# A change to a kernel

A Trainium2 kernel in raw Bass. Each change is traced through the code before it is run; then its result is given, and at the end why.

## The inputs

From the reference program:

~~~python
kernel_name = 'mk_conv_seq_d4_conv_nchw16_30ab2a'
~~~

The reference program's inputs, by name, type and shape:

~~~text
x: float32 [4, 16, 512, 512]
L0_conv_pos_w: float32 [16, 1, 3, 3]
L0_conv_pos_b: float32 [16]
L0_conv_alpha1: float32 [1, 1, 16]
L0_conv_beta1: float32 [1, 1, 16]
L0_conv_color1: float32 [16, 16]
L0_conv_qkv_w: float32 [48, 16]
L0_conv_qkv_b: float32 [48]
L0_conv_proj_w: float32 [16, 16]
L0_conv_proj_b: float32 [16]
L0_conv_alpha2: float32 [1, 1, 16]
L0_conv_beta2: float32 [1, 1, 16]
L0_conv_color2: float32 [16, 16]
L0_conv_fc1_w: float32 [64, 16]
L0_conv_fc1_b: float32 [64]
L0_conv_fc2_w: float32 [16, 64]
L0_conv_fc2_b: float32 [16]
L1_conv_alpha_param: float32 []
L1_conv_beta_param: float32 []
L2_conv_w1: float32 [16, 16, 3, 3]
L2_conv_b1: float32 [16]
L2_conv_w2: float32 [16, 16, 3, 3]
L2_conv_b2: float32 [16]
L3_conv_w1: float32 [16, 16, 3, 3]
L3_conv_b1: float32 [16]
L3_conv_w2: float32 [16, 16, 3, 3]
L3_conv_b2: float32 [16]
~~~

## The kernel

This version passes the check below. Parts that the changes do not touch are left out, as marked.

~~~python
from contextlib import ExitStack
import concourse.bass as bass
from concourse import mybir
F32 = mybir.dt.float32
F32R = mybir.dt.float32r
ALU = mybir.AluOpType
ACT = mybir.ActivationFunctionType
AX = mybir.AxisListType
STEPS = 10
def attention_stage(nc, x, dst, wt, DST_PAD=2):
    P = 128
    B, C, HP, WP = x.shape
    H, W = HP - 2, WP - 2
    WS = 8
    N = WS * WS
    HEADS, HD = 2, C // 2
    WR = P // C
    WC = 8
    CW = WC * WS
    T = WC * N
    RG = WR // 2
    SROWS = WR * WS
    STRIPS, PAIRS = H // SROWS, W // (2 * CW)
    BODIES = B * STRIPS * PAIRS
    CHUNKS = 2 * BODIES
    with ExitStack() as ctx:
        def sb(n, shape):
            return ctx.enter_context(nc.sbuf_tensor("att_" + n, shape, F32))
        def sem(n):
            return ctx.enter_context(nc.semaphore("att_" + n))
# ... lines 31 to 47 left out
        xs = sb("xs", [P, 2, T])
# ... lines 49 to 67 left out
        w_in, setup, w_made, w_ready = sem("w_in"), sem("setup"), sem("w_made"), sem("w_ready")
        x_in, out_stored, conv_step = [sem("x_even"), sem("x_odd")], [sem("out_even"), sem("out_odd")], sem("conv_step")
        q_made, k_made, v_made = sem("q_made"), sem("k_made"), sem("v_made")
        q_split, k_split, v_split = sem("q_split"), sem("k_split"), sem("v_split")
        s_made = [sem(f"s_made{p}") for p in range(2)]
        max_done, sub_done, exp_done = (
            [sem(f"{n}{rg}") for rg in range(RG)] for n in ("max_done", "sub_done", "exp_done"))
        t_made, t_copied, o_done = sem("t_made"), sem("t_copied"), sem("o_done")
        den_made, ln_done, rec_made = sem("den_made"), sem("ln_done"), sem("rec_made")
        pv_made = [sem(f"pv_made{p}") for p in range(2)]
        f1_made, gelu_done = ([sem(f"{n}{p}") for p in range(2)] for n in ("f1_made", "gelu_done"))
        proj_made, x2_done, f2_made, y_done, row_copied = (
            sem(n) for n in ("proj_made", "x2_done", "f2_made", "y_done", "row_copied"))
# ... lines 81 to 85 left out
        def wait(eng, s, value):
            if not isinstance(value, int) or value > 0:
                eng.wait_ge(s, value)
# ... lines 89 to 97 left out
        def there(c):
            return not isinstance(c, int) or 0 <= c < CHUNKS
        def after(eng, *users):
            for s, c in users:
                if there(c):
# ... lines 103 to 106 left out
        def _(sp):
# ... lines 108 to 112 left out
            def load(i, par):
                b, s, c = place(i, 2 * PAIRS)
                wait(sp, conv_step, (i - 1) * STEPS_OF_CONV)
                for w in range(WR):
                    src = x[bass.ds(b, 1), :, bass.ds(s * SROWS + w * WS, WS + 2), bass.ds(c * CW, CW + 2)]
                    sp.dma_start(xin[w * C:(w + 1) * C, par, :, :], src.rearrange("a c r w -> (a c) r w")).then_inc(x_in[par], 16)
            def store(k, half):
                b, s, c = place(k, PAIRS)
                sp.wait_ge(row_copied, (k + 1) * 2)
                for w in range(WR):
                    to = dst[bass.ds(b, 1), :, bass.ds(s * SROWS + w * WS + DST_PAD, WS), bass.ds(c * (2 * CW), 2 * CW)]
                    sp.dma_start(to.rearrange("a c r w -> (a c) r w"),
                                 out_rows[w * C:(w + 1) * C, half, :, :]).then_inc(out_stored[half], 16)
            for i in range(7):
                load(i, i % 2)
            with sp.Fori(0, (BODIES - 4) // 2) as k:
                for half in range(2):
                    load(k * 4 + half * 2 + 7, 1)
                    store(k * 2 + half, half)
                    load(k * 4 + half * 2 + 8, 0)
            load(CHUNKS - 1, 1)
            for k in range(BODIES - 4, BODIES):
                store(k, k % 2)
# ... lines 136 to 138 left out
        def _(pe):
# ... lines 140 to 151 left out
            def scores(i, par, p):
                if not there(i):
# ... lines 154 to 168 left out
            def turn(i, rg, half):
                if not there(i):
# ... lines 171 to 177 left out
            def values(i, par, p):
                if not there(i):
# ... lines 180 to 191 left out
            def sums(i, par):
                if not there(i):
# ... lines 194 to 201 left out
            def fc1(i, par, p):
                if not there(i):
# ... lines 204 to 213 left out
            def query(i, par):
                if not there(i):
# ... lines 216 to 218 left out
                pe.matmul(ps_m[1], w_qkv[:, 0, :], xs[:, par, :], start=True, stop=True).then_inc(q_made, 1)
            def key(i, par):
                if not there(i):
                    return
                after(pe, (y_done, i - 3), (rec_made, i - 2), (k_split, i - 1))
                pe.matmul(ps_m[0], w_qkv[:, 1, :], xs[:, par, :], start=True, stop=True).then_inc(k_made, 1)
            def value(i, par):
                if not there(i):
                    return
                after(pe, (q_split, i + 1), (x2_done, i - 1))
                for w in range(WC):
                    for h in range(HEADS):
                        mm = pe.matmul(ps_mm[N * h:N * h + N, 1, w * N:(w + 1) * N], xs[:, par, w * N:(w + 1) * N],
# ... lines 232 to 234 left out
            def fc2(i, par):
                if not there(i):
# ... lines 237 to 244 left out
            def project(i):
                if not there(i):
# ... lines 247 to 275 left out
        def _(act):
            act.wait_ge(w_ready, 2)
            def move_t(i, par, rg, half):
                if not there(i):
# ... lines 280 to 287 left out
            def exps(i, rg):
                if not there(i):
# ... lines 290 to 293 left out
            def split_q(i, par):
                if not there(i):
# ... lines 296 to 298 left out
                for r in range(2):
                    last = act.activation(qx[:, par, :, r, :], ps_m[1].rearrange("p (w n) -> p w n", n=N),
                                          ACT.Identity, bias=q_bias[:, r:r + 1], scale=q_scale[:, r:r + 1])
                last.then_inc(q_split, 1)
            def split_k(i, par):
                if not there(i):
# ... lines 305 to 307 left out
                for h in range(HEADS):
                    last = act.activation(kx[:, par, h, :], ps_m[0], ACT.Identity, bias=k_bias[:, h:h + 1],
                                          scale=head_mask[:, h:h + 1])
                last.then_inc(k_split, 1)
            def split_v(i, par):
                if not there(i):
# ... lines 314 to 322 left out
            def reciprocals(i):
                if not there(i):
# ... lines 325 to 327 left out
                act.activation(rec[:, :], ps_m[0], ACT.Ln).then_inc(ln_done, 1)
                act.wait_ge(ln_done, i + 1)
                act.activation(rec[:, :], rec[:, :], ACT.Exp, scale=-1.0).then_inc(rec_made, 1)
            def gelu(i, par, p):
                if not there(i):
# ... lines 333 to 335 left out
                act.activation(hid[:, par, 2 * p:2 * p + 2].rearrange("p j t -> p (j t)"), ps_mm[:, :, :].rearrange("p j t -> p (j t)"),
                               ACT.Gelu, bias=b_fc1[:, 0:1]).then_inc(gelu_done[p], 1)
            def to_rows(i, turn4):
                if not there(i):
# ... lines 340 to 371 left out
        def _(dve):
# ... lines 373 to 379 left out
            dve.tensor_tensor(b_fc1[:, :], ps_mm[:, 0, 3:4], b_fc1_in, ALU.add)
            dve.tensor_tensor(b_qkv[:, :], ps_mm[:, 0, 0:3], b_qkv_in, ALU.add).then_inc(setup, 1)
# ... lines 382 to 385 left out
            dve.tensor_tensor(b_out[:, :], ps_mm[:, 0, 4:5], b_proj, ALU.add).then_inc(w_ready, 1)
            dve.wait_ge(w_ready, 2)
            def conv(i, par, steps):
                if not there(i):
                    return
                for st in steps:
                    dy, dx = TAPS[st] if st < len(TAPS) else (1, 1)
                    view = xin[:, par, dy:dy + WS, dx:dx + CW]
                    if st == 0:
                        wait(dve, conv_step, i * STEPS_OF_CONV)
                        dve.wait_ge(x_in[par], (i + (2 - par)) * (8 * WR))
                        dve.tensor_scalar(acc[:, :, :], view, pos_w[:, 4:5], pos_b, ALU.mult, ALU.add).then_inc(conv_step, 1)
                        continue
                    dve.wait_ge(conv_step, i * STEPS_OF_CONV + st)
                    if st < len(TAPS):
                        w = pos_w[:, 3 * dy + dx:3 * dy + dx + 1]
                        dve.scalar_tensor_tensor(out=acc[:, :, :], in0=view, scalar=w, in1=acc[:, :, :],
                                                 op0=ALU.mult, op1=ALU.add).then_inc(conv_step, 1)
                    else:
                        wait(dve, x2_done, i - 1)
                        windows = [a.rearrange("p y (w x) -> p w y x", x=WS) for a in (acc[:, :, :], view)]
                        dve.tensor_tensor(xs[:, par, :].rearrange("p (w y x) -> p w y x", y=WS, x=WS), *windows,
                                          ALU.add).then_inc(conv_step, 1)
            def top(i, rg):
                if not there(i):
# ... lines 411 to 414 left out
                if there(i - 1):
# ... lines 416 to 419 left out
            def divide(i):
                if not there(i):
# ... lines 422 to 427 left out
            def residual(i, par):
                if not there(i):
# ... lines 430 to 432 left out
                dve.scalar_tensor_tensor(out=x2[:, par, :], in0=ps_m[1], scalar=b_out[:, 0:1], in1=xs[:, par, :],
                                         op0=ALU.add, op1=ALU.add).then_inc(x2_done, 1)
            def finish(i, par):
                if not there(i):
# ... lines 437 to 439 left out
                dve.scalar_tensor_tensor(out=y_sb[:, :], in0=ps_m[0], scalar=b_fc2, in1=x2[:, par, :],
                                         op0=ALU.add, op1=ALU.add).then_inc(y_done, 1)
# ... lines 442 to 456 left out
def attention_weights(a):
    import numpy as np
    C, WR, HID = 16, 8, 64
# ... lines 460 to 470 left out
    row = (p // C) % 2
    head = (p // (C // 2)) % 2
    scale = (C // 2) ** -0.5
    vec = np.concatenate(
        [np.tile(a["pos_w"].reshape(C, 9), (WR, 1)), tile(a["pos_b"]), tile(a["alpha1"]), tile(a["beta1"]), tile(a["alpha2"]),
         tile(a["beta2"])] + [tile(a["qkv_b"][C * k:C * k + C]) for k in range(3)] +
# ... lines 477 to 480 left out
    return dict(
        color=np.stack([blocks(a["color1"]), blocks(a["color2"])], axis=1),
        qkv=np.stack([blocks(np.ascontiguousarray(qkv[C * k:C * k + C].T)) for k in range(3)], axis=1),
# ... lines 484 to 511 left out
def surface_stage(nc, x1, u10, mats, alpha_in, beta_in, STEPS):
    P = 128
    IMAGES, HP, W = x1.shape
    HALO = 2
    H = HP - 2 * HALO
    R = 64
    OWN = R - 2 * HALO
    KT = 4
# ... lines 520 to 522 left out
    HI = GI // 2
    GROUPS = IMAGES // GI
    UNITS = HI * KT + 1
    FIRST = HI // 2
    REST_UNIT = FIRST * KT
    TOTAL = GROUPS * STEPS * UNITS
    NM = mats.shape[1]
    EPS = 1e-6
    DT = 0.01
    TAPS = {
# ... lines 533 to 535 left out
        "B": [(-2, 6), (-1, 7), (1, 8), (2, 9)],
        "C": [(-2, 10), (-1, 11), (0, 12), (1, 11), (2, 10)],
# ... lines 538 to 543 left out
    LOW, HIGH = slice(0, R), slice(R, P)
    TILES = [(0, LOW, LOW), (0, HIGH, HIGH), (1, LOW, HIGH), (1, HIGH, LOW)]
    HALVES = [(0, slice(0, P), slice(0, P)), (1, LOW, HIGH), (1, HIGH, LOW)]
    def unit0(j):
        return j * KT + (1 if j >= FIRST else 0)
    with ExitStack() as ctx:
        def sb(name, shape, dt=F32):
            return ctx.enter_context(nc.sbuf_tensor(name, shape, dt))
        def sem(name):
            return ctx.enter_context(nc.semaphore(name))
        u = sb("surf_u", [P, UNITS, 2, W + 4])
# ... lines 555 to 560 left out
        bufs = {n: sb("surf_" + n, [P, 2, 2, W]) for n in
                ("Ac", "Bc", "Cc", "B2", "Ha", "Hc", "ds", "rK", "rH", "nK", "m")}
        pq = sb("surf_pq", [P, 2, 2, 2, W])
        p2q2 = sb("surf_p2q2", [P, 2, 2, 2, W])
        for i, n in enumerate("pq"):
            bufs[n + "c"] = pq[:, :, i]
            bufs[n + "2"] = p2q2[:, :, i]
        banks = [ctx.enter_context(nc.psum_tensor(f"surf_ps{i}", [P, 2, W], F32)) for i in range(4)]
        init_loaded, init_set, init_done = (sem(n) for n in ("init_loaded", "init_set", "init_done"))
        batches, moved, unit_ready, updated = sem("batches"), sem("moved"), sem("unit_ready"), sem("updated")
        made = {n: sem("made_" + n) for n in "pqABC"}
        copied = {n: sem("copied_" + n) for n in "pqABC"}
        clipped = {n: sem("clipped_" + n) for n in ("pq", "A", "B", "C")}
        squared = {n: sem("squared_" + n) for n in ("pq", "B")}
        g_sum, ac_done, numk, pq_done, t12_done, numh, u_added = (
            sem(n) for n in ("g_sum", "ac_done", "numk", "pq_done", "t12_done", "numh", "u_added"))
        den_squared, den_ln, g_ln, g_pow, pow_ln, rk_done, rh_done = (
            sem(n) for n in ("den_squared", "den_ln", "g_ln", "g_pow", "pow_ln", "rk_done", "rh_done"))
        sums_begun, taps_begun = sem("sums_begun"), sem("taps_begun")
        t1_done, t2_done, m_done = sem("t1_done"), sem("t2_done"), sem("m_done")
        k_made, k_clipped, h_scaled, h_clipped, s_done, s_clipped = (
            sem(n) for n in ("k_made", "k_clipped", "h_scaled", "h_clipped", "s_done", "s_clipped"))
        def here(unit):
            return not isinstance(unit, int) or 0 <= unit < TOTAL
        def wait(eng, s, value):
            if not isinstance(value, int) or value > 0:
                eng.wait_ge(s, value)
        def flat(ap):
            return ap.rearrange("p t w -> p (t w)")
        def buf(n, par):
            return flat(bufs[n][:, par])
# ... lines 592 to 597 left out
        def _(sp):
# ... lines 599 to 602 left out
            def landed(c):
                sp.wait_ge(moved, c)
                sp.sem_inc(batches, 1)
            def load_pair(g, j):
                for t in range(2):
                    img = g * GI + (j + t * HI)
                    for b in range(2 * KT):
                        sp.dma_start(u[R * (b % 2):R * (b % 2) + R, unit0(j) + b // 2, t, 2:W + 2],
                                     x1[bass.ds(img, 1), HALO + TOP[b]:HALO + TOP[b] + R, :].rearrange("a p w -> p (a w)")).then_inc(moved, 16)
            def load_rests(g):
                for t in range(2):
                    for j in range(HI):
                        img = g * GI + (j + t * HI)
                        sp.dma_start(u[j * BLOCK:(j + 1) * BLOCK, REST_UNIT, t, 2:W + 2],
                                     x1[bass.ds(img, 1), HALO + REST_TOP:HALO + REST_TOP + BLOCK, :].rearrange("a p w -> p (a w)")).then_inc(moved, 16)
            def store_pair(g, j):
                for t in range(2):
                    img = g * GI + (j + t * HI)
                    for b in range(2 * KT):
                        lo, hi = OWNED[b]
                        sp.dma_start(u10[bass.ds(img, 1), HALO + TOP[b] + lo:HALO + TOP[b] + hi, :].rearrange("a p w -> p (a w)"),
                                     u[R * (b % 2) + lo:R * (b % 2) + hi, unit0(j) + b // 2, t, 2:W + 2]).then_inc(moved, 16)
            def store_rests(g):
                for t in range(2):
                    for j in range(HI):
                        img = g * GI + (j + t * HI)
                        sp.dma_start(u10[bass.ds(img, 1), 2 * HALO + REST_TOP:2 * HALO + REST_TOP + REST, :].rearrange("a p w -> p (a w)"),
                                     u[j * BLOCK + HALO:(j + 1) * BLOCK - HALO, REST_UNIT, t, 2:W + 2]).then_inc(moved, 16)
# ... lines 631 to 652 left out
            for j in range(HI):
                if j == FIRST:
# ... lines 655 to 657 left out
                    sp.sem_inc(unit_ready, 1)
# ... lines 659 to 661 left out
                sp.sem_inc(unit_ready, KT)
# ... lines 663 to 665 left out
            def exchange(done, before):
# ... lines 667 to 675 left out
                sp.sem_inc(unit_ready, STEP_A - 1)
# ... lines 677 to 681 left out
                sp.sem_inc(unit_ready, UNITS - STEP_A + 1)
            def boundary(g, done, before, load):
                c = before
                for j in range(HI):
                    if j == FIRST:
# ... lines 687 to 690 left out
                        if load:
# ... lines 692 to 694 left out
                            sp.sem_inc(unit_ready, 1)
# ... lines 696 to 701 left out
                    if load:
# ... lines 703 to 705 left out
                        sp.sem_inc(unit_ready, KT)
            BD = 16 * (2 * (loads_pair * HI + rests) + 2 * HI)
            GROUP_MOVES = (STEPS - 1) * EX + BD
            if GROUPS > 1:
                with sp.Fori(0, GROUPS - 1) as g:
                    with sp.Fori(0, STEPS - 1) as s:
                        exchange(g * (STEPS * UNITS) + s * UNITS, g * GROUP_MOVES + s * EX + n0)
                    boundary(g, g * (STEPS * UNITS) + (STEPS - 1) * UNITS, g * GROUP_MOVES + ((STEPS - 1) * EX + n0), True)
            last = GROUPS - 1
            with sp.Fori(0, STEPS - 1) as s:
                exchange(s * UNITS + last * STEPS * UNITS, s * EX + (last * GROUP_MOVES + n0))
            boundary(last, last * STEPS * UNITS + (STEPS - 1) * UNITS, last * GROUP_MOVES + (STEPS - 1) * EX + n0, False)
        @block.tensor
        def _(pe):
            pe.wait_ge(init_loaded, 48)
            def unit(n, k, first):
                pe.wait_ge(unit_ready, n + 1)
                for name in ORDER:
                    taps, ps = TAPS[name], bank(name)
                    if name == "C":
                        pe.wait_ge(copied["p"], n + 1)
                    elif not first:
                        pe.wait_ge(copied["C" if name == "p" else name], n)
                    pe.sem_inc(taps_begun, 1)
                    for i, (off, mat) in enumerate(taps):
                        for t, rows, out in TILES:
                            mm = pe.matmul(ps[out, t, :], matf[rows, mat, :], u[rows, k, t, off + 2:off + 2 + W],
                                           start=(i == 0), stop=(i == len(taps) - 1))
                    mm.then_inc(made[name], 1)
            for k in range(UNITS):
                unit(k, k, k == 0)
            for k in range(UNITS, 5 * UNITS):
                unit(k, k % UNITS, False)
            with pe.Fori(5 * UNITS, TOTAL, 5 * UNITS) as n:
                for k in range(5 * UNITS):
                    unit(n + k, k % UNITS, False)
        @block.scalar
        def _(act):
            act.preload_act_table_set("natural_log_exp_and_others")
            def slot(n, par):
                o = 1 - par
                if here(n):
                    act.wait_ge(made["p"], n + 1)
                    wait(act, pq_done, n - 1)
                    act.activation(buf("pc", par), flat(bank("p")[:, :, :]), ACT.Copy).then_inc(copied["p"], 1)
                    act.wait_ge(made["A"], n + 1)
                    wait(act, t1_done, n - 1)
                    wait(act, ac_done, n - 1)
                    act.activation(buf("Ac", par), flat(bank("A")[:, :, :]), ACT.Copy).then_inc(copied["A"], 1)
                    act.wait_ge(made["q"], n + 1)
                    act.activation(buf("qc", par), flat(bank("q")[:, :, :]), ACT.Copy).then_inc(copied["q"], 1)
                if here(n - 3):
                    act.wait_ge(pow_ln, n - 2)
                    act.activation(buf("rH", o), buf("rH", o), ACT.Exp, scale=-1.0).then_inc(rh_done, 1)
                if here(n):
                    act.wait_ge(made["B"], n + 1)
                    wait(act, m_done, n - 1)
                    wait(act, squared["B"], n - 1)
                    act.activation(buf("Bc", par), flat(bank("B")[:, :, :]), ACT.Copy).then_inc(copied["B"], 1)
# ... lines 765 to 775 stand in the diff
                    act.activation(buf("Cc", par), flat(bank("C")[:, :, :]), ACT.Copy).then_inc(copied["C"], 1)
                if here(n - 2):
                    act.wait_ge(g_ln, n - 1)
                    act.activation(buf("rH", par), buf("rH", par), ACT.Exp, scale=1.5).then_inc(g_pow, 1)
                    act.wait_ge(den_ln, n - 1)
                    act.activation(buf("rK", par), buf("rK", par), ACT.Exp, scale=-1.0).then_inc(rk_done, 1)
                if here(n):
                    act.wait_ge(clipped["pq"], n + 1)
                    act.activation(both(p2q2, par), both(pq, par), ACT.Square).then_inc(squared["pq"], 1)
                if here(n - 1):
                    act.wait_ge(clipped["B"], n)
                    wait(act, k_made, n - 2)
                    act.activation(buf("B2", o), buf("Bc", o), ACT.Square).then_inc(squared["B"], 1)
                if here(n - 2):
                    act.wait_ge(g_pow, n - 1)
                    act.activation(buf("rH", par), buf("rH", par), ACT.Ln, bias=EPS, scale=2.0).then_inc(pow_ln, 1)
            for n in range(4):
                slot(n, n % 2)
            with act.Fori(4, TOTAL - 2, 2) as n:
                slot(n, 0)
                slot(n + 1, 1)
            for n in range(TOTAL - 2, TOTAL + 3):
                slot(n, n % 2)
        @block.gpsimd
        def _(pool):
# ... lines 801 to 839 stand in the diff
            for c in (0, W + 2):
                dve.memset(u[:, :, :, c:c + 2].rearrange("p k t w -> p (k t) w"), 0.0).then_inc(init_set, 1)
            dve.wait_ge(init_set, 2)
            dve.sem_inc(init_done, 1)
            dve.wait_ge(init_loaded, 48)
            dve.scalar_tensor_tensor(out=absab[:, :], in0=ab[:, :], scalar=-1.0, in1=ab[:, :], op0=ALU.mult, op1=ALU.max).then_inc(init_set, 1)
            dve.wait_ge(init_set, 3)
            CLIP = (10.0, -10.0, ALU.min, ALU.max)
            def slot(n, par):
                o = 1 - par
                if here(n):
                    dve.wait_ge(copied["A"], n + 1)
                    dve.tensor_scalar(buf("Ac", par), buf("Ac", par), *CLIP).then_inc(clipped["A"], 1)
                if here(n - 3):
                    dve.wait_ge(h_scaled, n - 2)
                    dve.tensor_scalar(buf("rH", o), buf("rH", o), clip_h[:, 0:1], clip_h[:, 1:2], ALU.min, ALU.max).then_inc(h_clipped, 1)
                if here(n):
                    dve.wait_ge(copied["p"], n + 1)
                    dve.wait_ge(copied["q"], n + 1)
                    dve.tensor_scalar(both(pq, par), both(pq, par), *CLIP).then_inc(clipped["pq"], 1)
                if here(n - 3):
                    dve.wait_ge(k_clipped, n - 2)
                    dve.wait_ge(h_clipped, n - 2)
                    wait(dve, u_added, (n - 4) * 48)
                    dve.scalar_tensor_tensor(out=buf("ds", o), in0=buf("nK", o), scalar=minus_alpha, in1=buf("rH", o),
                                             op0=ALU.mult, op1=ALU.add).then_inc(s_done, 1)
                if here(n - 1):
                    dve.wait_ge(clipped["A"], n)
                    dve.wait_ge(clipped["C"], n)
                    wait(dve, s_done, n - 2)
                    dve.scalar_tensor_tensor(out=buf("nK", o), in0=buf("Ac", o), scalar=-1.0, in1=buf("Cc", o),
                                             op0=ALU.mult, op1=ALU.mult).then_inc(ac_done, 1)
                    dve.wait_ge(pq_done, n)
                    dve.wait_ge(clipped["B"], n)
                    dve.tensor_tensor(buf("m", o), buf("m", o), buf("Bc", o), ALU.mult).then_inc(m_done, 1)
                if here(n):
                    dve.wait_ge(copied["C"], n + 1)
                    dve.tensor_scalar(buf("Cc", par), buf("Cc", par), *CLIP).then_inc(clipped["C"], 1)
                    dve.wait_ge(squared["pq"], n + 1)
                    dve.wait_ge(clipped["A"], n + 1)
                    wait(dve, t12_done, (n - 1) * 16)
                    dve.scalar_tensor_tensor(out=buf("Ha", par), in0=buf("q2", par), scalar=1.0, in1=buf("Ac", par),
                                             op0=ALU.add, op1=ALU.mult).then_inc(t1_done, 1)
                    dve.wait_ge(copied["B"], n + 1)
                    dve.tensor_scalar(buf("Bc", par), buf("Bc", par), *CLIP).then_inc(clipped["B"], 1)
                if here(n - 3):
                    dve.wait_ge(s_done, n - 2)
                    dve.tensor_scalar(buf("ds", o), buf("ds", o), DT, -DT, ALU.min, ALU.max).then_inc(s_clipped, 1)
                if here(n - 2):
                    dve.wait_ge(rk_done, n - 1)
                    dve.wait_ge(numk, (n - 1) * 16)
                    dve.tensor_tensor(buf("nK", par), buf("nK", par), buf("rK", par), ALU.mult).then_inc(k_made, 1)
                    dve.wait_ge(rh_done, n - 1)
                    dve.wait_ge(numh, (n - 1) * 16)
                    dve.scalar_tensor_tensor(out=buf("rH", par), in0=buf("Hc", par), scalar=beta, in1=buf("rH", par),
                                             op0=ALU.mult, op1=ALU.mult).then_inc(h_scaled, 1)
                if here(n - 4):
                    dve.wait_ge(u_added, (n - 3) * 48)
                    uv = u[:, bass.ds((n - 4) % UNITS, 1), :, 2:W + 2].rearrange("p a t w -> p (a t) w")
                    dve.tensor_scalar(uv[:, :, 0:W:W - 1], uv[:, :, 1:W - 1:W - 3], 1.0, None, ALU.mult).then_inc(updated, 1)
                if here(n):
                    dve.wait_ge(clipped["C"], n + 1)
                    wait(dve, h_scaled, n - 1)
                    dve.scalar_tensor_tensor(out=buf("Hc", par), in0=buf("p2", par), scalar=1.0, in1=buf("Cc", par),
                                             op0=ALU.add, op1=ALU.mult).then_inc(t2_done, 1)
                    dve.wait_ge(clipped["pq"], n + 1)
                    wait(dve, numh, (n - 1) * 16)
                    dve.scalar_tensor_tensor(out=buf("m", par), in0=buf("pc", par), scalar=-2.0, in1=buf("qc", par),
                                             op0=ALU.mult, op1=ALU.mult).then_inc(pq_done, 1)
                if here(n - 2):
                    dve.wait_ge(k_made, n - 1)
                    dve.tensor_scalar(buf("nK", par), buf("nK", par), 5.0, -5.0, ALU.min, ALU.max).then_inc(k_clipped, 1)
# ... lines 912 to 919 left out
            with dve.Fori(4, TOTAL - 2, 2) as n:
                slot(n, 0)
                slot(n + 1, 1)
            for n in range(TOTAL - 2, TOTAL + 4):
                slot(n, n % 2)
PAIRS_A_GROUP = 4
TAPS_X = 3
def conv_chain(nc, src, mix_with, dst, weights, bias, edge):
    P = 128
    Q = 32
    B, C, HP, W = src.shape
    PAD = (HP - dst.shape[2]) // 2
    G4 = PAIRS_A_GROUP
    GROUPS = dst.shape[2] // (2 * G4)
    LAST = GROUPS
    RING = 4 * G4
    LOADS = 16 * 2 * B
    with ExitStack() as ctx:
        def sb(n, shape):
            return ctx.enter_context(nc.sbuf_tensor("chain_" + n, shape, F32))
        def sem(n):
            return ctx.enter_context(nc.semaphore("chain_" + n))
        w_sb = sb("w", [P, 4, 2, TAPS_X, Q])
        b_sb = sb("b", [P, 4])
        e_sb = sb("e", [P, 6])
        us = sb("us", [P, 4, G4, W])
        xs = sb("xs", [P, 4, G4, W])
        image = sb("image", [P, RING, W + 2])
        hidden = sb("hidden", [P, 2, B, W + 2])
        middle = sb("middle", [P, RING, W + 2])
        deep = sb("deep", [P, 2, B, W + 2])
# ... lines 951 to 957 stand in the diff
        c3_made, c4_begun, c4_made = sem("c3_made"), sem("c4_begun"), sem("c4_made")
        hidden_done, middle_done, deep_done, out_done = (
            sem(n) for n in ("hidden_done", "middle_done", "deep_done", "out_done"))
        stored = [sem(f"stored{k}") for k in range(2)]
        def wait(eng, s, value):
            if not isinstance(value, int) or value > 0:
                eng.wait_ge(s, value)
        def there(m):
            return not isinstance(m, int) or 0 <= m <= LAST
        def first(m):
            return isinstance(m, int) and m == 0
        def final(m):
            return isinstance(m, int) and m == LAST
        def every_cycle(eng, cycle):
            for t in range(-1, 4):
                cycle(t, t % 4)
            with eng.Fori(4, LAST - 7, 4) as t:
                for k in range(4):
                    cycle(t + k, k)
            for t in range(LAST - 4, LAST + 3):
                cycle(t, t % 4)
        def outs_of(m):
            return range(1, G4) if first(m) else range(1) if final(m) else range(G4)
        block = ctx.enter_context(nc.Block())
        @block.sync
        def _(sp):
# ... lines 984 to 1001 stand in the diff
            pe.wait_ge(padded, 4)
            def across(m, conv, to, ring, shift, made):
                pe.sem_inc(taps_begun, 1)
                for half in range(2):
                    for dx in range(TAPS_X):
                        for q in range(1 if final(m) else G4):
                            if (first(m) and q == 0 and half == 0) or (final(m) and half == 1):
                                continue
                            lone = (first(m) and q == 0) or final(m)
                            for b in range(B):
                                mm = pe.matmul(to[Q * q:Q * q + Q, b, :], w_sb[Q * b:Q * b + Q, conv, half, dx, :],
                                               ring[Q * b:Q * b + Q, (q + half - 1 + shift) % RING, dx:dx + W],
                                               start=(dx == 0 and (half == 0 or lone)), stop=(dx == TAPS_X - 1 and (half == 1 or lone)))
                mm.then_inc(made, 1)
            def along(m, par, conv, to, rows, half, made):
                pe.sem_inc(taps_begun, 1)
                for dx in range(TAPS_X):
                    for i in outs_of(m):
                        q, p = (i, par) if half else ((i - 1) % G4, par if i else 1 - par)
                        for b in range(B):
                            mm = pe.matmul(to[Q * b:Q * b + Q, i, :], w_sb[Q * q:Q * q + Q, conv, half, dx, :],
                                           rows[Q * q:Q * q + Q, p, b, dx:dx + W],
                                           start=(half == 0 and dx == 0), stop=(half == 1 and dx == TAPS_X - 1))
                mm.then_inc(made, 1)
            def conv1(m, r):
                if not there(m):
                    return
                pe.wait_ge(mix_done, GROUPS if final(m) else m + 1)
                wait(pe, middle_done, m)
                across(m, 0, ps[0], image, G4 * r, c1_made)
            def conv2(m, r, half):
                if not there(m):
# ... lines 1034 to 1040 left out
            def conv3(m, r):
                if not there(m):
                    return
                pe.wait_ge(middle_done, LAST + 1 if final(m) else m + 2)
                wait(pe, out_done, m)
                across(m, 2, ps[1], middle, G4 * r + 1, c3_made)
            def conv4(m, r, half):
                if not there(m):
# ... lines 1049 to 1055 left out
            def cycle(t, r):
                conv2(t, r, 0)
                conv3(t - 2, (r - 2) % 4)
                conv2(t, r, 1)
                conv4(t - 2, (r - 2) % 4, 0)
                conv1(t + 1, (r + 1) % 4)
                conv4(t - 2, (r - 2) % 4, 1)
            every_cycle(pe, cycle)
        @block.scalar
        def _(act):
            act.wait_ge(w_in, 48)
            act.wait_ge(padded, 4)
            def relu(m, par, conv, of, to):
                if first(m) or final(m):
                    e, n = (3 * (conv // 2) + (0 if first(m) else 1), P if first(m) else Q)
                    mask = 2 if first(m) else 5
                    return act.activation(to[0:n, par, :, 1:W + 1], of[0:n, :, :], ACT.Relu,
                                          bias=e_sb[0:n, e:e + 1], scale=e_sb[0:n, mask:mask + 1])
                return act.activation(to[:, par, :, 1:W + 1], of[:, :, :], ACT.Relu, bias=b_sb[:, conv:conv + 1])
            def hide(m, r):
                if not there(m):
                    return
                act.wait_ge(c1_made, m + 1)
                relu(m, r % 2, 0, ps[0], hidden).then_inc(hidden_done, 1)
            def deepen(m, r):
                if not there(m):
# ... lines 1082 to 1105 stand in the diff
                dve.memset(a[:, :, 0:W + 2:W + 1], 0.0).then_inc(padded, 1)
            for a in (hidden, deep):
                dve.memset(a[:, :, :, 0:W + 2:W + 1].rearrange("p k b w -> p (k b) w"), 0.0).then_inc(padded, 1)
            dve.wait_ge(padded, 4)
            dve.wait_ge(w_in, 48)
# ... lines 1111 to 1119 stand in the diff
            def add_image(m, r):
                if not there(m):
                    return
                dve.wait_ge(c2_made, m + 1)
                dve.wait_ge(mix_done, GROUPS if final(m) else m + 1)
                lo, hi = outs_of(m)[0], outs_of(m)[-1] + 1
                cuts = [lo, 1, hi] if r == 0 and lo == 0 and hi > 1 else [lo, hi]
                for a, b in zip(cuts, cuts[1:]):
                    s = (G4 * r + a - 1) % RING
                    last = dve.scalar_tensor_tensor(out=middle[:, G4 * r + a:G4 * r + b, 1:W + 1], in0=ps[0][:, a:b, :],
                                                    scalar=b_sb[:, 1:2], in1=image[:, s:s + b - a, 1:W + 1], op0=ALU.add, op1=ALU.add)
                last.then_inc(middle_done, 1)
            def add_middle(m, r):
                if not there(m):
                    return
                dve.wait_ge(c4_made, m + 1)
                dve.wait_ge(middle_done, m + 1)
                wait(dve, stored[r % 2], (m - r % 2) * (LOADS // 2))
                a, b = outs_of(m)[0], outs_of(m)[-1] + 1
                dve.scalar_tensor_tensor(out=outs[:, r % 2, a:b, :], in0=ps[1][:, a:b, :], scalar=b_sb[:, 3:4],
                                         in1=middle[:, G4 * r + a:G4 * r + b, 1:W + 1], op0=ALU.add, op1=ALU.add).then_inc(out_done, 1)
            mix(0, 0)
            def cycle(t, r):
                add_middle(t - 3, (r - 3) % 4)
                mix(t + 2, (r + 2) % 4)
                add_image(t, r)
            every_cycle(dve, cycle)
            add_middle(LAST, LAST % 4)
def chain_weights(ws):
    import numpy as np
    C = ws[0].shape[0]
    m = np.zeros((2, C, len(ws), 2, TAPS_X, 2, C), ws[0].dtype)
# ... lines 1152 to 1158 left out
    return np.tile(m.reshape(2 * C, len(ws), 2, TAPS_X, 2 * C), (4, 1, 1, 1, 1))
# ... lines 1160 to 1171 left out
def build(nc, ins, out):
    B, C, H, W = out.shape
    def scratch(name):
        return nc.dram_tensor(name, (B, C, H + 4, W), F32, kind="Internal").ap()
# ... lines 1176 to 1205 left out
~~~

## The check

Each version is built for the chip and then run in the instruction-level simulator with its race detector on. The run must end, and the outputs must be finite and agree with the reference within bounds. A version can fail by a data race, a semaphore race, a deadlock, NaN or inf, wrong values, a read of memory that it has not written, or a refusal by the build. The simulator fills memory that was never written with NaN and refuses most reads of bytes that still belong to an earlier tile.

## Change 1, to the kernel above

~~~diff
--- before.py
+++ after.py
@@ -765,11 +765,11 @@
                 if here(n - 2):
                     act.wait_ge(g_sum, (n - 1) * 16)
                     wait(act, k_made, n - 3)
-                    act.activation(buf("rK", par), buf("p2", par), ACT.Square, bias=1.0).then_inc(den_squared, 1)
+                    act.activation(buf("rK", par), buf("q2", par), ACT.Square, bias=1.0).then_inc(den_squared, 1)
                     act.wait_ge(den_squared, n - 1)
                     act.activation(buf("rK", par), buf("rK", par), ACT.Ln, bias=EPS).then_inc(den_ln, 1)
                     wait(act, s_done, n - 3)
-                    act.activation(buf("rH", par), buf("p2", par), ACT.Ln, bias=1.0 + EPS).then_inc(g_ln, 1)
+                    act.activation(buf("rH", par), buf("q2", par), ACT.Ln, bias=1.0 + EPS).then_inc(g_ln, 1)
                 if here(n):
                     act.wait_ge(made["C"], n + 1)
                     wait(act, t2_done, n - 1)
@@ -801,39 +801,42 @@
             def slot(n, par):
                 o = 1 - par
                 if here(n - 1):
+                    pool.wait_ge(ac_done, n)
+                    pool.wait_ge(squared["B"], n)
+                    wait(pool, numk, (n - 1) * 16)
+                    pool.sem_inc(sums_begun, 1)
+                    pool.dma_start(buf("nK", o), buf("B2", o), accum_op=ALU.add).then_inc(numk, 16)
+                if here(n):
+                    pool.wait_ge(squared["pq"], n + 1)
+                    pool.wait_ge(t1_done, n + 1)
+                    wait(pool, g_sum, n * 16)
+                    pool.sem_inc(sums_begun, 1)
+                    pool.dma_start(buf("q2", par), buf("p2", par), accum_op=ALU.add).then_inc(g_sum, 16)
+                if here(n - 3):
+                    pool.wait_ge(s_clipped, n - 2)
+                    wait(pool, u_added, (n - 3) * 48)
+                    pool.sem_inc(sums_begun, 1)
+                    k, ds = bass.ds((n - 3) % UNITS, 1), bufs["ds"][:, o]
+                    for t, rows, found in HALVES:
+                        pool.dma_start(u[rows, k, t, 2:W + 2].rearrange("p a w -> p (a w)"), ds[found, t, :], accum_op=ALU.add).then_inc(u_added, 16)
+                if here(n - 1):
                     pool.wait_ge(t12_done, n * 16)
                     pool.wait_ge(m_done, n)
                     wait(pool, numh, (n - 1) * 16)
                     pool.sem_inc(sums_begun, 1)
                     pool.dma_start(buf("Hc", o), buf("m", o), accum_op=ALU.add).then_inc(numh, 16)
                 if here(n):
+                    pool.wait_ge(t1_done, n + 1)
                     pool.wait_ge(t2_done, n + 1)
-                    pool.wait_ge(squared["pq"], n + 1)
-                    wait(pool, g_sum, n * 16)
-                    pool.sem_inc(sums_begun, 1)
-                    pool.dma_start(buf("p2", par), buf("q2", par), accum_op=ALU.add).then_inc(g_sum, 16)
-                    pool.wait_ge(t1_done, n + 1)
                     wait(pool, t12_done, n * 16)
                     pool.sem_inc(sums_begun, 1)
                     pool.dma_start(buf("Hc", par), buf("Ha", par), accum_op=ALU.add).then_inc(t12_done, 16)
-                    pool.wait_ge(ac_done, n + 1)
-                    pool.wait_ge(squared["B"], n + 1)
-                    wait(pool, numk, n * 16)
-                    pool.sem_inc(sums_begun, 1)
-                    pool.dma_start(buf("nK", par), buf("B2", par), accum_op=ALU.add).then_inc(numk, 16)
-                if here(n - 2):
-                    pool.wait_ge(s_clipped, n - 1)
-                    wait(pool, u_added, (n - 2) * 48)
-                    pool.sem_inc(sums_begun, 1)
-                    k, ds = bass.ds((n - 2) % UNITS, 1), bufs["ds"][:, par]
-                    for t, rows, found in HALVES:
-                        pool.dma_start(u[rows, k, t, 2:W + 2].rearrange("p a w -> p (a w)"), ds[found, t, :], accum_op=ALU.add).then_inc(u_added, 16)
             for n in range(4):
                 slot(n, n % 2)
             with pool.Fori(4, TOTAL - 2, 2) as n:
                 slot(n, 0)
                 slot(n + 1, 1)
-            for n in range(TOTAL - 2, TOTAL + 2):
+            for n in range(TOTAL - 2, TOTAL + 3):
                 slot(n, n % 2)
         @block.vector
         def _(dve):
@@ -951,7 +954,7 @@
         outs = sb("outs", [P, 2, G4, W])
         ps = [ctx.enter_context(nc.psum_tensor(f"chain_ps{k}", [P, 4, W], F32)) for k in range(2)]
         w_in, padded = sem("w_in"), sem("padded")
-        loaded = [sem(f"loaded{k}") for k in range(4)]
+        loaded = [[sem(f"{n}_loaded{k}") for k in range(4)] for n in ("u", "x")]
         scaled, mix_done = sem("scaled"), sem("mix_done")
         taps_begun = sem("taps_begun")
         c1_made, c2_begun, c2_made = sem("c1_made"), sem("c2_begun"), sem("c2_made")
@@ -984,18 +987,38 @@
             sp.dma_start(w_sb[:], weights).then_inc(w_in, 16)
             sp.dma_start(b_sb[:, :], bias).then_inc(w_in, 16)
             sp.dma_start(e_sb[:, :], edge).then_inc(w_in, 16)
-            def load(t, r):
+            def load(t, r, pieces):
                 if isinstance(t, int) and not 0 <= t < GROUPS:
                     return
-                wait(sp, mix_done, t - 3)
-                for to, of in ((us, src), (xs, mix_with)):
-                    for b in range(B):
-                        for s in range(2):
-                            rows = of[b, :, bass.ds(t * (2 * G4) + (PAD + s), 2 * G4 - 1), :]
-                            sp.dma_start(to[Q * b + C * s:Q * b + C * s + C, r], rows[:, 0:2 * G4 - 1:2, :]).then_inc(loaded[r], 16)
+                if pieces[0] == 0:
+                    wait(sp, mix_done, t - 3)
+                for k in pieces:
+                    if k >= 2:
+                        sp.wait_ge(loaded[k % 2][r], (t - r) * (LOADS // 4) + 16 * (k // 2))
+                    (to, of), b, s = ((us, src), (xs, mix_with))[k % 2], k // 4, k // 2 % 2
+                    rows = of[b, :, bass.ds(t * (2 * G4) + (PAD + s), 2 * G4 - 1), :]
+                    sp.dma_start(to[Q * b + C * s:Q * b + C * s + C, r], rows[:, 0:2 * G4 - 1:2, :]).then_inc(loaded[k % 2][r], 16)
+            def store(m, r, pieces):
+                if not there(m):
+                    return
+                if pieces[0] == 0:
+                    sp.wait_ge(out_done, m + 1)
+                n, k0 = len(outs_of(m)), outs_of(m)[0]
+                for k in pieces:
+                    b, s = k // 2, k % 2
+                    rows = dst[b, :, bass.ds(m * (2 * G4) + (2 * k0 - 2 + s), 2 * n - 1), :]
+                    sp.dma_start(rows[:, 0:2 * n - 1:2, :],
+                                 outs[Q * b + C * s:Q * b + C * s + C, r % 2, k0:k0 + n]).then_inc(stored[r % 2], 16)
+            def cycle(t, r):
+                for k in range(8):
+                    load(t + 4, r, range(2 * k, 2 * k + 2))
+                    store(t - 3, (r - 3) % 4, range(k, k + 1))
             for t in range(3):
-                load(t, t)
-            every_cycle(sp, lambda t, r: load(t + 4, r))
+                load(t, t, range(16))
+            every_cycle(sp, cycle)
+            store(LAST, LAST % 4, range(8))
+            for k in range(2):
+                sp.wait_ge(stored[k], LOADS * ((LAST - k) // 2 + 1))
         @block.tensor
         def _(pe):
             pe.wait_ge(w_in, 48)
@@ -1082,24 +1105,10 @@
                     return
                 act.wait_ge(c3_made, m + 1)
                 relu(m, r % 2, 2, ps[1], deep).then_inc(deep_done, 1)
-            def store(m, r):
-                if not there(m):
-                    return
-                act.wait_ge(out_done, m + 1)
-                n, k = len(outs_of(m)), outs_of(m)[0]
-                for b in range(B):
-                    for s in range(2):
-                        rows = dst[b, :, bass.ds(m * (2 * G4) + (2 * k - 2 + s), 2 * n - 1), :]
-                        act.dma_start(rows[:, 0:2 * n - 1:2, :],
-                                      outs[Q * b + C * s:Q * b + C * s + C, r % 2, k:k + n]).then_inc(stored[r % 2], 16)
             def cycle(t, r):
-                store(t - 3, (r - 3) % 4)
                 deepen(t - 2, (r - 2) % 4)
                 hide(t + 1, (r + 1) % 4)
             every_cycle(act, cycle)
-            store(LAST, LAST % 4)
-            for k in range(2):
-                act.wait_ge(stored[k], LOADS * ((LAST - k) // 2 + 1))
         @block.vector
         def _(dve):
             for a in (image, middle):
@@ -1111,9 +1120,10 @@
             def mix(t, r):
                 if isinstance(t, int) and not 0 <= t < GROUPS:
                     return
-                dve.wait_ge(loaded[r], (t + (4 - r)) * (LOADS // 2))
+                dve.wait_ge(loaded[1][r], (t + (4 - r)) * (LOADS // 4))
                 dve.tensor_scalar(xs[:, r], xs[:, r], 0.3, None, ALU.mult).then_inc(scaled, 1)
                 dve.wait_ge(scaled, t + 1)
+                dve.wait_ge(loaded[0][r], (t + (4 - r)) * (LOADS // 4))
                 wait(dve, c1_made, t - 2)
                 dve.scalar_tensor_tensor(out=image[:, G4 * r:G4 * r + G4, 1:W + 1], in0=us[:, r], scalar=0.7, in1=xs[:, r],
                                          op0=ALU.mult, op1=ALU.add).then_inc(mix_done, 1)
~~~

### Trace

1. The diff, hunk by hunk.
- Scalar slot: the `rK` Square and the first `rH` Ln read `q2` instead of `p2`.
- Pool slot: the order becomes numk(n-1), g_sum(n), u_added(n-3), numh(n-1), t12(n). `g_sum` now accumulates `p2` into `q2`. The `nK` sum is one slot later, on index `o`; the `u` update is one slot later, with `ds[:, o]`. The tail is one slot longer.
- Chain semaphores: `loaded[4]` becomes `loaded[2][4]`.
- Sync block: loads are issued in `pieces`, and stores are interleaved with them.
- Scalar block: `store` and its final waits leave.
- Vector `mix`: waits on `loaded[1][r]`, then on `loaded[0][r]`.

2. Is `q2` intact when `Ha` needs it? Vector t1(n) reads `q2` after `squared["pq"]`, then increments `t1_done`. Pool does `wait_ge(t1_done, n + 1)` before `dma_start(buf("q2", par), buf("p2", par), ...)`. The accumulation cannot overtake that read. Vector t2 reads `p2`, which the DMA now only reads as its source. Scalar reads the sum behind `wait_ge(g_sum, (n - 1) * 16)`, which for unit n-2 is its full count. The formulas use the same value p²+q².

3. The old g_sum wait also implied t2_done, and that implication is gone. Can Scalar overwrite `p2` too early? Squares for unit 6 write parity 0, where t2(4) read. In Scalar slot 6 the C copy first executes `wait(act, t2_done, n - 1)`, value 5, so unit 4 has completed. It stands before the Square of `both(pq, par)`. The DMA that read `p2` and wrote `q2` is covered by g_sum ≥ 80 in the same slot. Scalar's own reads of `q2` are completed by the waits on `den_squared` and `g_ln`, value 5 each. The overwrite is ordered against all its users.

4. Delayed nK sum. In Pool slot 5, `o`=0, unit 4: waits ac_done ≥5, squared B ≥5, numk ≥64. The destination `nK[0]` was written by Vector slot 5 with ac(4). Vector slot 6 waits numk ≥ (6-1)*16=80, exactly five sums. `B2[0]` is rewritten in Scalar slot 7 after `k_made` ≥5, and k_made(4) waited for numk. Vector rewrites `nK[0]` in slot 7 after s_done ≥5, downstream of the same sum. Values and parity agree.

5. Delayed `u` addition. In Pool slot 5 it handles unit 2, `ds[:, 0]`, s_clipped ≥3, u_added ≥96. Vector slot 5 made exactly `ds[0]` for unit 2. Vector slot 6 copies edge columns of unit 2 after u_added ≥144, and that is 3*48. Vector slot 7 rewrites `ds[0]` for unit 4 after `(n - 4) * 48` = 144. The three DMAs share a semaphore, but every wait demands their full total, and the next group cannot begin before it. For slot 3, unit 0 gives index 0; inside the loop n starts at 4 and n-3 is positive.

6. Can the reordered Pool queue close a cycle? Pool slot n needs, in order, ac(n-1), squared B(n-1), squared pq(n), t1(n), s_clip(n-3), m(n-1), t2(n). Vector slot n produces all of the Vector ones. Its own Pool needs are u_added(n-5), t12(n-2), numk(n-2), numh(n-2), u_added(n-4): all are issued by Pool slot n-1 or earlier. Vector also needs squared pq(n) from Scalar slot n. Scalar there needs g_sum(n-2), from Pool slot n-2. The far-reaching wait is h_scaled(n-2), which needs `rh_done` from Scalar slot n+1. That needs Tensor's p, A, q of unit n+1 and `pq_done`, t1, ac of n-1, earlier in Vector order. `updated` stays in the same Vector slot, so its supply to the sync engine has not moved in order. The exchange waits are left out; the printed increments do not create a new cycle.

7. Other reuse. `Ha(n)` waits t12_done for n-2; `Hc(n)` waits h_scaled for n-2; `m(n)` waits numh for n-2. numh(n-1) still follows `wait_ge(t12_done, n * 16)`, satisfied by the previous slot's last DMA. Pool's last u update is n=TOTAL+2, unit TOTAL-1; Vector reaches TOTAL+3 for `updated`. Nothing is skipped.

8. Load counts. The partition layout gives Q*B=128, so B=4 and LOADS=128. Pieces 0..15 give b=k//4, s=k//2%2 and tensor k%2: all 8 blocks of `us` and all 8 of `xs`. Each semaphore gains 128 per load. For t=r=0, k=2 waits 16, k=15 waits 112. For t=5, r=1, k=3 waits 4*32+16=144. `mix(5, 1)` waits (5+3)*32=256 on each, two full loads. Index 0 is `us` and index 1 is `xs`, as `mix` assumes. Piece 0 waits `mix_done`, t-3, before overwriting the ring slot; piece 1 follows on the queue. Only one DMA per semaphore is in flight within a load, so partial increments cannot mix. The Trainium skill's DMA page warns about shared completion semaphores; this chain meets the warning.

9. Stores. Eight pieces cover b=0..3, s=0..1, and add 128 to `stored[r % 2]`. Piece 0 waits `out_done` m+1. `add_middle(2)` waits (2-0)*64=128, the full store of unit 0; unit 3 waits 128 on the odd one. m=0 gives n=3, k0=1, rows starting at s; m=LAST gives n=1, k0=0. The final waits are LAST//2+1 stores on the even semaphore and (LAST-1)//2+1 on the odd one. Destination slices match the removed code.

10. Does the interleaving deadlock? Sync cycle t needs mix(t), made in Vector cycle t-2, and out(t-3), made in Vector cycle t. Vector cycle t needs stored(t-5), from sync cycle t-2, and load(t+2), also cycle t-2. Sync cycle t-2 in turn needs out(t-5), Vector cycle t-2. Dependencies go strictly backward. At t=-1 load 3 is issued and store(-4) returns. The loop's highest load is LAST-1, and the explicit last store follows cycle LAST+2.

11. Removing Scalar's `out_done` wait: was it protecting `deep`? deepen(m) overwrites a buffer last read by conv4(m-1), whose half 0 reads `1 - par`. Scalar waits `c3_made`, m+1; conv3(m) is preceded by `wait(pe, out_done, m)`, and add_middle(m-1) waited c4_made(m-1). That chain is explicit. For `hidden`, `wait(pe, middle_done, m)` in conv1 plays the same role through c2_made.

12. Legality: the accumulating DMAs stay on gpsimd with F32 SBUF operands, plain stores move to sync, and Scalar reads SBUF. Four more semaphores are small against the 256 on the core, of which some are reserved; no buffer grows. Whether an omitted line waits on `sums_begun` is not visible; each unit still increments it five times.

13. Forecast: no fault was found. The riskiest new access is Scalar overwriting `p2` after g_sum stopped implying t2; `wait(act, t2_done, n - 1)` before the C copy closes it. The remaining doubt is the omitted exchange code. The version should pass.

Verdict before the run: it passes the check (chance of passing: 90 in 100).

### Result

The version passed the check. It also gave the right result on a Trainium2 chip.

## Why change 1 passed

A near version failed with a semaphore race:

~~~text
SemaphoreRace: SP (I-26480) waits for semaphore $196 chain_loaded0 >= 16, which can be met by SP (I-26477) (incremented it to 16) and also by SP (I-26478) (incremented it to 32): on hardware the wait may pass after either.
~~~

From that version to this one (the hunks that bear on the fault; 4 others are left out):

~~~diff
--- before.py
+++ after.py
@@ -952,5 +955,5 @@
         ps = [ctx.enter_context(nc.psum_tensor(f"chain_ps{k}", [P, 4, W], F32)) for k in range(2)]
         w_in, padded = sem("w_in"), sem("padded")
-        loaded = [sem(f"loaded{k}") for k in range(4)]
+        loaded = [[sem(f"{n}_loaded{k}") for k in range(4)] for n in ("u", "x")]
         scaled, mix_done = sem("scaled"), sem("mix_done")
         taps_begun = sem("taps_begun")
@@ -985,5 +988,4 @@
             sp.dma_start(b_sb[:, :], bias).then_inc(w_in, 16)
             sp.dma_start(e_sb[:, :], edge).then_inc(w_in, 16)
-            PACE = 2
             def load(t, r, pieces):
                 if isinstance(t, int) and not 0 <= t < GROUPS:
@@ -992,9 +994,9 @@
                     wait(sp, mix_done, t - 3)
                 for k in pieces:
-                    if k >= PACE:
-                        sp.wait_ge(loaded[r], (t - r) * (LOADS // 2) + 16 * (k + 1 - PACE))
+                    if k >= 2:
+                        sp.wait_ge(loaded[k % 2][r], (t - r) * (LOADS // 4) + 16 * (k // 2))
                     (to, of), b, s = ((us, src), (xs, mix_with))[k % 2], k // 4, k // 2 % 2
                     rows = of[b, :, bass.ds(t * (2 * G4) + (PAD + s), 2 * G4 - 1), :]
-                    sp.dma_start(to[Q * b + C * s:Q * b + C * s + C, r], rows[:, 0:2 * G4 - 1:2, :]).then_inc(loaded[r], 16)
+                    sp.dma_start(to[Q * b + C * s:Q * b + C * s + C, r], rows[:, 0:2 * G4 - 1:2, :]).then_inc(loaded[k % 2][r], 16)
             def store(m, r, pieces):
                 if not there(m):
@@ -1119,7 +1121,8 @@
                 if isinstance(t, int) and not 0 <= t < GROUPS:
                     return
-                dve.wait_ge(loaded[r], (t + (4 - r)) * (LOADS // 2))
+                dve.wait_ge(loaded[1][r], (t + (4 - r)) * (LOADS // 4))
                 dve.tensor_scalar(xs[:, r], xs[:, r], 0.3, None, ALU.mult).then_inc(scaled, 1)
                 dve.wait_ge(scaled, t + 1)
+                dve.wait_ge(loaded[0][r], (t + (4 - r)) * (LOADS // 4))
                 wait(dve, c1_made, t - 2)
                 dve.scalar_tensor_tensor(out=image[:, G4 * r:G4 * r + G4, 1:W + 1], in0=us[:, r], scalar=0.7, in1=xs[:, r],
~~~

The load throttle could break most easily. For `t=0`, pieces 0 and 1 are both in flight when piece 2 waits. In the near version both incremented `loaded[r]`. With `PACE = 2` the wait was `(t - r) * (LOADS // 2) + 16 * (k + 1 - PACE)` = 16. The message names that wait: `chain_loaded0 >= 16` can be met by I-26477 or by I-26478.

The rule comes from the message and from the Trainium skill's DMA page: DMAs in flight together finish independently, so an intermediate total on a semaphore they share does not say which one landed.

Here `loaded[k % 2][r]` gives the `us` and `xs` loads separate semaphores. Piece 2 waits for 16 on the first, which only piece 0 can have raised; piece 3 does so on the second, for piece 1. Each later piece waits for its predecessor on the same semaphore, so one DMA per semaphore is in flight, two within one load; the next load has its own semaphores for its slot. Before a slot is reloaded, `wait(sp, mix_done, t - 3)` follows a `mix` that waited for both full counts.

`mix` must then wait twice, for `xs` before scaling and for `us` before blending; for `t=5`, 256 each. In the near version `mix` waited for the full total, so its ambiguous wait only paced loads. Harm on a chip was not run; this version passed there.

In the surface stage `wait_ge(t1_done, n + 1)` keeps `q2` intact before the sum.

The trace in hindsight. The forecast was right. Step 8 decided it: it counted 128 per semaphore and load, waits of 16, 112 and 144, and "Only one DMA per semaphore is in flight within a load", the property the near version lacked. Steps 2 to 5 close the surface reordering with counts that hold on recount. Step 13 ranked the `p2` overwrite as riskiest, while the near run failed at the load semaphores. Steps 6 and 12 left the exchange waits and any wait on `sums_begun` open, and step 11 leaned on `conv2` and `conv4`, whose bodies are left out. The pass settles these for the simulator run, and the chip run gave the right result.

To carry over. When a change throttles DMAs by waiting on a partial total, check that each DMA the wait does not count raises that semaphore only after the wait, or after the increments that the wait counts. When the semaphore is split, check that each consumer waits for the full count of the one that covers the bytes it reads.
